# A change to a kernel

A Trainium2 kernel in raw Bass. Each change is traced through the code before it is run; then its result is given, and at the end why.

## The inputs

From the reference program:

~~~python
kernel_name = 'mk_metaformer_d1_conv_nhwc256_r4_1f0901'
~~~

The reference program's inputs, by name, type and shape:

~~~text
x: float32 [1, 128, 32, 64]
L0_conv_protein_pair: float32 [1, 128, 128, 64]
L0_conv_compound_pair: float32 [1, 32, 32, 64]
L0_conv_z_mask: float32 [1, 128, 32, 1]
L0_conv_ln_w: float32 [64]
L0_conv_ln_b: float32 [64]
L0_conv_lnc_w: float32 [32]
L0_conv_lnc_b: float32 [32]
L0_conv_g1_w: float32 [32, 64]
L0_conv_g1_b: float32 [32]
L0_conv_g2_w: float32 [32, 64]
L0_conv_g2_b: float32 [32]
L0_conv_l1_w: float32 [32, 64]
L0_conv_l1_b: float32 [32]
L0_conv_l2_w: float32 [32, 64]
L0_conv_l2_b: float32 [32]
L0_conv_eg_w: float32 [64, 64]
L0_conv_eg_b: float32 [64]
L0_conv_las_w: float32 [64, 32]
L0_conv_las_b: float32 [64]
L0_ffn_W_gat: float32 [64, 16]
L0_ffn_att_src: float32 [4, 4]
L0_ffn_att_dst: float32 [4, 4]
L0_ffn_b_gat: float32 [16]
L0_ffn_ln_gamma: float32 [16]
L0_ffn_ln_beta: float32 [16]
L0_ffn_W1: float32 [4, 64, 128]
L0_ffn_b1: float32 [4, 128]
L0_ffn_W2: float32 [4, 128, 64]
L0_ffn_b2: float32 [4, 64]
L0_ffn_edge_index: int32 [2, 262144]
~~~

## The kernel

This version passes the check below. Parts that the changes do not touch are left out, as marked.

~~~python
from contextlib import ExitStack
import concourse.bass as bass
from concourse import mybir
from concourse.alu_op_type import AluOpType as ALU
F32 = mybir.dt.float32
BF16 = mybir.dt.bfloat16
I32 = mybir.dt.int32
ACT = mybir.ActivationFunctionType
AX = mybir.AxisListType
P = 128
NC = 32
E = 64
C = 32
NODES = P * NC
LAST = NODES - 1
HEADS, EXPERTS = 4, 4
HF = HEADS * EXPERTS
ROW = HF + 2 * HEADS
HIDDEN = 2 * E
EDGES = 262144
EC = EDGES // P
OWNED = NC * NODES
NONE = -1.0e30
FOLDS = (1024, 512, 256, 128)
TAKES = (16, 24, 32, 48)
LIST = FOLDS[-1] + sum(TAKES)
SLOTS = 176
Y2 = P * 8
TAKE23, TAKE4 = 40, 8
W2 = 2 * P + TAKE23 + TAKE4
RPG = 2
FEATS = 8
RPT = P // FEATS
# ... lines 34 to 41 left out
PAIRS_F = EXPERTS * 4
PARTS = (0, 112, 152, SLOTS)
SOMETIMES = (160, 168)
# ... lines 45 to 54 stand in the diff
    def up(self):
        self.n += 1
        return 1
def build(nc, x, pp, comp, edges, early, late, out,
          force_general=False):
    ctx = ExitStack()
    def sb(name, shape, dt=F32):
        return ctx.enter_context(nc.sbuf_tensor(name, shape, dt))
    def sem(name):
        return ctx.enter_context(nc.semaphore(name))
    node_rows = nc.dram_tensor("node_rows", (NODES, ROW), F32, kind="Internal").ap()
# ... lines 66 to 69 left out
    stage_b = sb("stage_b", [P, EXPERTS * NC * E])
    stage_c = sb("stage_c", [P, 6400])
    def carve(region, dt=F32):
        at = [0]
        def take(*shape):
            n = 1
            for d in shape:
                n *= d
            words = n if dt == F32 or dt == I32 else n // 2
            ap = region[:, at[0]:at[0] + words]
            at[0] += words
            assert at[0] <= region.shape[1]
            if dt != F32:
                ap = ap.bitcast(dt)
            if len(shape) == 1:
                return ap
            names = "abcd"[:len(shape)]
            sizes = {c: d for c, d in zip(names, shape)}
            return ap.rearrange(f"p ({' '.join(names)}) -> p {' '.join(names)}", **sizes)
        return take
# ... lines 90 to 95 left out
    a4 = carve(stage_a, I32)
    gen_dst, gen_src = a4(EC), a4(EC)
    gen_keys, gen_plain = (stage_a[:, n * EC:(n + 1) * EC] for n in (2, 3))
    a5 = carve(stage_a[:, 4 * EC:16384])
# ... lines 100 to 104 left out
    payload = a5(HEADS + HF)
    escore, emax, expo = a5(HEADS), a5(HEADS), a5(2, HEADS)
# ... lines 107 to 114 stand in the diff
    b1_ = carve(stage_b)
    sig = b1_(NC, 2 * E)
    ab = b1_(NC, E)
    abT = b1_(8, P)
    nb = b1_(NC, C)
    ab2 = nb.rearrange("p j c -> p (j c)").rearrange("p (c k) -> p c k", k=NC)
    yexp = carve(stage_b)(EXPERTS, NC, E)
    edst, esrc = stage_c[:, 0:EC].bitcast(I32), stage_c[:, EC:2 * EC].bitcast(I32)
    gath = carve(stage_c)(SLOTS, ROW)
    c1b_ = carve(stage_c, BF16)
    feats = c1b_(FEATS, LIST)
    turned_feats = c1b_(P // RPT, LIST)
    c1_ = carve(stage_c[:, FEATS * LIST:SLOTS * ROW])
    coll = c1_(Y2)
    keyi = carve(stage_c[:, FEATS * LIST:], I32)(5, LIST)
    clamped = carve(stage_c[:, SLOTS * ROW:6400])(EC)
# ... lines 131 to 137 left out
    ident = sb("ident", [P, P])
# ... lines 139 to 143 left out
    ones_col = sb("ones_col", [P, P])
    iota_j = sb("iota_j", [P, NC])
    iota_i = sb("iota_i", [P, NC], I32)
# ... lines 147 to 153 stand in the diff
    parts = sb("parts", [3, 2, 4 * E], BF16)
    ones_row = sb("ones_row", [3, P], BF16)
    before = sb("before", [P, EXPERTS, EXPERTS])
    bias1 = sb("bias1", [3, 4 * E])
    beta_mean = sb("beta_mean", [P, EXPERTS])
    early_w, late_w = sb("early_w", [P, EARLY_W]), sb("late_w", [P, LATE_W])
    ew, lw = carve(early_w[:, :]), carve(late_w[:, :])
    wT, lasT = ew(3 * E), ew(E)
    bdz, bdp, bdcp = ew(2, 3 * E), ew(2, E), ew(2, E)
# ... lines 163 to 169 stand in the diff
    xr = sb("xr", [P, 4, XT])
    tT = sb("tT", [P, 2, 4, P])
# ... lines 172 to 177 left out
    rows = sb("rows", [P, NC, ROW])
    last_row = sb("last_row", [P, ROW])
    number_i, outer_i, middle_i, inner_i = (xnT[:, n, :].bitcast(I32) for n in range(4))
    outer_f, middle_f, inner_f, square_f, square_2, square_3, pf = (xnT[:, n, :] for n in range(4, 11))
    work = xn[:, :, :].rearrange("p j e -> p (j e)")
    ccand = stats[:, 0:W3]
    left = clamped
    hp1, hq1 = work[:, 0:1024], work[:, 1024:2048]
    hp2, hq2, hr, fs = (left[:, 512 * n:512 * (n + 1)] for n in range(4))
    hx, fy = work[:, 0:512], work[:, 512:1024]
    hq3, hx1, fx2 = (work[:, 1024 + 256 * n:1280 + 256 * n] for n in range(3))
    hm, hn = left[:, 0:256], left[:, 256:512]
    hb, hz, fw, fc = (left[:, 512 + 128 * n:640 + 128 * n] for n in range(4))
    CLAMPED_TAKES = ((fc, 40), (fw, 16), (fx2, 24), (fy, 32), (fs, 8))
    cidx = work[:, W3:2 * W3].bitcast(I32)
    cdigit = work[:, 0:W3].bitcast(I32)
    hi16, lo16 = work[:, 2 * W3:5 * W3 // 2].bitcast(BF16), work[:, W3:3 * W3 // 2].bitcast(BF16)
# ... lines 195 to 201 left out
    counts = sb("counts", [P, 5])
# ... lines 203 to 216 left out
    odd_i = sb("odd_i", [P, 1], I32)
    count_i = sb("count_i", [P, 64], I32)
# ... lines 219 to 225 stand in the diff
    count_k = bdc[:, :, :, :].rearrange("p a b c -> p (a b c)").bitcast(BF16).rearrange("p (k c) -> p k c", c=REP)
    tgt_ps = bank[7][:, 0:SLOTS]
    digit_ps = [bank[6 + h][:, 0:W3 // 2] for h in range(2)]
    pair_ps = bank[4][:, 0:P]
    per_key_ps = bank[4][:, P:P + 64]
    vec, act_, pe_, pool_ = sem("vec"), sem("act"), sem("pe"), sem("pool")
    x_in, edges_in, comp_in, params_in = (sem(n) for n in ("x_in", "edges_in", "comp_in", "params_in"))
    pp_in = [sem(f"pp_in{n}") for n in range(P // GT)]
    consts = sem("consts")
    bias_made, bias_copied, weights_scaled = sem("bias_made"), sem("bias_copied"), sem("weights_scaled")
    diagonals_zero = sem("diagonals_zero")
    summed, centered, squared, sumsq, normed = sem("summed"), sem("centered"), sem("squared"), sem("sumsq"), sem("normed")
# ... lines 238 to 244 stand in the diff
    x1_ready, xn_centered, xn_squared, xn_sumsq, xn_std, xn_ready, gat_done, rows_ready, rows_stored, last_in = (
        sem(n) for n in ("x1_ready", "xn_centered", "xn_squared", "xn_sumsq", "xn_std", "xn_ready", "gat_done",
                         "rows_ready", "rows_stored", "last_in"))
    keys_ready, keys_counted, feats_ready, feats_stored, feats_in, shown, keys_taken = (
        sem(n) for n in ("keys_ready", "keys_counted", "feats_ready", "feats_stored", "feats_in", "shown",
# ... lines 250 to 252 left out
        sem(n) for n in ("more_ready", "more_summed", "more_known", "gathered_more", "last_gathered"))
    clamped_parts = sem("clamped_parts")
    numbers, row_weights = sem("numbers"), sem("row_weights")
    missing_ready, missing_summed, flag_ready, idx_ready, tails_ready, head_started = (
        sem(n) for n in ("missing_ready", "missing_summed", "flag_ready", "idx_ready", "tails_ready", "head_started"))
    gathered = [sem(f"gathered{n}") for n in range(len(PARTS) - 1)]
    onehots_ready, hist_used, hist_copied, hist_summed, counting_ready = (
        sem(n) for n in ("onehots_ready", "hist_used", "hist_copied", "hist_summed", "counting_ready"))
# ... lines 261 to 267 stand in the diff
    def v3(ap, inner):
        return ap.rearrange("p (a b) -> p a b", b=inner)
    def wide(ap, n):
        return ap.unsqueeze(2).to_broadcast([ap.shape[0], ap.shape[1], n])
    NX, NCP, NPR, NLAS = NC // 2, 1, P // 8, NC // 8
# ... lines 273 to 285 left out
    EARLY = NX + NCP + 8
# ... lines 287 to 295 left out
    def _(sp):
# ... lines 297 to 318 left out
        with sp.If(sp.value_load(flag[0:1, 0:1], min_val=0, max_val=1) > 0):
# ... lines 320 to 324 left out
            sp.wait_ge(gen_written, 16 * EC)
# ... lines 326 to 328 left out
        for n, (a, b) in enumerate(zip(OUT_PARTS, OUT_PARTS[1:])):
# ... lines 330 to 334 left out
        sp.wait_ge(out_stored, 16 * (len(OUT_PARTS) - 1))
    @block.gpsimd
# ... lines 337 to 343 stand in the diff
        g.dma_start(late_w[:, :], late).then_inc(late_in, 16)
        g.memset(ident[:, :], 0.0).then_inc(pool_, t.up())
        g.memset(ones_col[:, :], 1.0).then_inc(pool_, t.up())
        g.memset(ones_row[:, :], 1.0).then_inc(pool_, t.up())
        g.memset(eps[:, 0:1], 1e-6).then_inc(pool_, t.up())
        g.memset(eps[:, 1:2], 1e-5).then_inc(pool_, t.up())
        g.iota(iota_i[:, :], [[1, NC]], base=0, channel_multiplier=0).then_inc(pool_, t.up())
        g.iota(own_i[:, :], [[0, 1]], base=0, channel_multiplier=SLOTS).then_inc(pool_, t.up())
        g.memset(row_block[:, :], 1.0).then_inc(pool_, t.up())
        g.memset(before[:, :, :], 0.0).then_inc(pool_, t.up())
        pool.wait_ge(pool_, t.n)
        g.affine_select(out=ident[:, :], in_=ident[:, :], compare_op=ALU.not_equal, fill=1.0, base=0,
                        pattern=[[-1, P]], channel_multiplier=1).then_inc(pool_, t.up())
        g.tensor_copy(iota_j[:, :], iota_i[:, :]).then_inc(pool_, t.up())
        g.tensor_copy(own[:, :], own_i[:, :]).then_inc(pool_, t.up())
        for e in range(1, EXPERTS):
            g.memset(before[:, e, 0:e], 1.0).then_inc(pool_, t.up())
        pool.wait_ge(pool_, t.n)
        for sign, base in ((1, 0), (-1, FEATS - 1)):
            g.affine_select(out=row_block[:, :], in_=row_block[:, :], compare_op=ALU.is_ge, fill=0.0, base=base,
                            pattern=[[-sign * FEATS, RPT]], channel_multiplier=sign).then_inc(pool_, t.up())
            pool.wait_ge(pool_, t.n)
        pool.wait_ge(row_weights, 1)
        g.tensor_tensor(owner_w[:, :, :], row_w[:, :].unsqueeze(1).to_broadcast([P, RPT, P]), wide(row_block[:, :], P),
                        ALU.mult).then_inc(pool_, t.up())
        pool.wait_ge(pool_, t.n)
        g.tensor_tensor(same_pair[:, :].rearrange("p (u v) -> p u v", v=2),
                        ident[:, 0:P:2].unsqueeze(2).to_broadcast([P, 64, 2]),
                        ident[:, 1:P:2].unsqueeze(2).to_broadcast([P, 64, 2]), ALU.add).then_inc(pool_, t.up())
        g.iota(count_i[:, :], [[1, 64]], base=FIRST_K, channel_multiplier=0).then_inc(pool_, t.up())
# ... lines 374 to 384 stand in the diff
            part = tiles[:, a:a + m, :]
            g.tensor_scalar(tmean[:, a:a + m], tsum[:, a:a + m], 1.0 / E, None, ALU.mult).then_inc(pool_, t.up())
            pool.wait_ge(pool_, t.n)
            g.tensor_tensor(part, xin[:, a:a + m, :] if a < XT else part, wide(tmean[:, a:a + m], E), ALU.subtract) \
# ... lines 389 to 405 stand in the diff
                        ALU.mult).then_inc(masked_ab, 1)
        g.tensor_tensor(ab[:, :, 0:C], ab[:, :, 0:C], wide(mask[:, :], C), ALU.mult).then_inc(masked_ab, 1)
        g.tensor_tensor(sig[:, :, E:2 * E], sig[:, :, E:2 * E], wide(mask[:, :], E), ALU.mult).then_inc(masked_ab, 1)
        pool.wait_ge(blocks_done, 2)
        g.tensor_copy(count_k, count_i[:, :].unsqueeze(2).to_broadcast([P, 64, REP])).then_inc(counting_ready, 1)
        g.memset(gath[:, SOMETIMES[0]:SLOTS, :], 0.0).then_inc(pool_, t.up())
        pool.wait_ge(pool_, t.n)
        pool.wait_ge(rows_stored, 16)
        for n, (a, b) in enumerate(zip(PARTS, PARTS[1:])):
# ... lines 415 to 468 left out
    def _(act):
        a_ = nc.scalar
        t = Tally(act_)
        def square(n):
# ... lines 473 to 476 left out
            a_.activation(v3(squares[n % 2][:, 0:m * E], E), tiles[:, a:a + m, :], ACT.Square).then_inc(squared, 1)
        def copy_turned(n, dst):
            act.wait_ge(turned, n + 1)
            a_.activation(dst, v3(bank[n % 2][:, :], P), ACT.Copy).then_inc(copied, 1)
        def copy_tile(n):
            if n >= 2:
                act.wait_ge(projected, 4 * (n - 1) if n - 2 < 4 else (NX + NCP if n - 2 == 4 else NX + NCP + n - 6))
            copy_turned(n, tT[:, n % 2])
        def sigmoid(n):
            act.wait_ge(projected, n + 1)
            ps = project_bank(n)
            if n < NX:
                a_.activation(sig[:, x_tiles(n), :], v3(ps[:, 0:6 * E], 3 * E)[:, :, E:3 * E], ACT.Sigmoid) \
                    .then_inc(sigmoided, 1)
            else:
# ... lines 492 to 518 stand in the diff
            else:
                if n in (5, 7):
# ... lines 521 to 529 stand in the diff
            act.wait_ge(bank_read, NX + 1)
            act.wait_ge(diagonals_zero, 1)
            for r in range(4):
                for c4 in range(4):
                    ins = a_.activation(bdc[C * c4:C * (c4 + 1), :, c4, r:NC:4],
                                        cpw[C * r:C * (r + 1), :, c4:C:4].rearrange("k t g -> k g t"), ACT.Copy)
            ins.then_inc(bdc_ready, 1)
        def pair_bank(n):
            sigmoid(n)
            k = n - NX - NCP
# ... lines 540 to 546 left out
        for m in range(SHOWS):
# ... lines 548 to 562 left out
            elif m == AT_TURN_NB + 1:
                act.wait_ge(projected, NX + NCP + NPR)
# ... lines 565 to 567 left out
        a_.activation(nstat[:, 2], nstat[:, 1], ACT.Sqrt, bias=eps[:, 1:2], scale=1.0 / E).then_inc(xn_std, 1)
# ... lines 569 to 572 left out
        def gelu(k):
            act.wait_ge(hidden_done, k + 1)
            if k >= 2:
                act.wait_ge(y_done, k - 1)
# ... lines 577 to 591 stand in the diff
            for what in (carry, wgt):
                a_.activation(what[:, :, a:b], what[:, :, a:b], ACT.Exp).then_inc(exps_done, 1)
# ... lines 594 to 604 stand in the diff
        act.wait_ge(flag_ready, 1)
        with act.If(act.value_load(flag[0:1, 0:1], min_val=0, max_val=1) > 0):
            with act.Fori(0, EC) as step:
                act.wait_ge(gen_exp, step + 1)
                a_.activation(expo, expo, ACT.Exp).then_inc(gen_exped, 1)
        act.wait_ge(fin_wanted, 1)
        a_.activation(fin[:, 0:3], fin[:, 0:3], ACT.Exp).then_inc(fin_done, 1)
        act.wait_ge(fin_wanted, 2)
        a_.activation(nstat[:, 2], nstat[:, 1], ACT.Sqrt, bias=eps[:, 1:2], scale=1.0 / HF).then_inc(fin_done, 1)
        act.wait_ge(fin_wanted, 3)
        a_.activation(fin[:, 3], fin[:, 3], ACT.Exp).then_inc(fin_done, 1)
    @block.tensor
    def _(pe):
        p_ = nc.tensor
# ... lines 619 to 623 left out
        def turn(n, sources):
            if n >= 2:
                pe.wait_ge(copied, n - 1)
            for m, src in enumerate(sources):
                mm = p_.transpose(bank[n % 2][:, P * m:P * (m + 1)], src, ident[:, :])
# ... lines 629 to 632 left out
        def project_x(n, b, m):
            for q in range(2):
                if n + q >= 4:
                    pe.wait_ge(bank_read, n + q - 3)
                p_.matmul(v3(project_bank(n + q)[:, 0:6 * E], 3 * E), ones_row[:, :],
                          zbias[:, 0:3 * E].unsqueeze(1).to_broadcast([3, 2, 3 * E]), start=True, stop=False,
                          skip_group_check=True)
            for h in range(2):
                for q in range(2):
                    half = slice(E * q, E * (q + 1))
                    mm = p_.matmul(project_bank(n + q)[:, 3 * E * h:3 * E * (h + 1)], tT[half, b, m + h, :],
# ... lines 644 to 646 left out
        def project_comp(n, b):
            pe.wait_ge(bank_read, n - 3)
            ps = project_bank(n)
            p_.matmul(v3(ps[:, :], E), ones_row[:, :], cbias[:, :].unsqueeze(1).to_broadcast([3, 8, E]),
                      start=True, stop=False, skip_group_check=True)
            for m in range(4):
                mm = p_.matmul(ps[:, 2 * E * m:2 * E * (m + 1)], tT[:, b, m, :], bdcp.rearrange("p a b -> p (a b)"),
                               start=False, stop=True, skip_group_check=True)
            mm.then_inc(projected, 1)
        def project_protein(n, b):
            pe.wait_ge(bank_read, n - 1)
            ps = bank[2 + n % 2]
            p_.matmul(v3(ps[:, :], E), ones_row[:, :], pbias[:, :].unsqueeze(1).to_broadcast([3, 8, E]),
                      start=True, stop=False, skip_group_check=True)
            for m in range(4):
                mm = p_.matmul(ps[:, 2 * E * m:2 * E * (m + 1)], tT[:, b, m, :], bdp.rearrange("p a b -> p (a b)"),
# ... lines 663 to 688 left out
        def blocks(g):
            ps = bank[6 + g // 4][:, P * (g % 4):P * (g % 4 + 1)]
            p_.matmul(ps, abT[:, g, :], bdc[:, g].rearrange("p c j -> p (c j)"), start=True, stop=False,
                      skip_group_check=True)
            for c in range(4):
                mm = p_.matmul(ps[:, NC * c:NC * (c + 1)], ppc[:, 4 * g + c, :], ab[:, :, 4 * g + c], start=False,
# ... lines 695 to 697 left out
        def project_last(m):
# ... lines 699 to 702 left out
            ps = bank[2 + k % 2]
            p_.matmul(v3(ps[:, :], E), ones_row[:, :], zbias[:, 3 * E:4 * E].unsqueeze(1).to_broadcast([3, 8, E]),
                      start=True, stop=False, skip_group_check=True)
            for h in range(2):
                g = 2 * m + h
                mm = p_.matmul(ps[:, 4 * E * h:4 * E * (h + 1)], tT[:, g // 4, g % 4, :],
                               bdlas.rearrange("p a b -> p (a b)"), start=False, stop=True, skip_group_check=True)
            mm.then_inc(projected, 1)
        for m in range(SHOWS):
# ... lines 712 to 717 left out
            for r in range(RPG):
                row = RPG * m + r
                ps, keys = bank[4 + m % 2][:, LIST * r:LIST * (r + 1)], turned_feats[:, row // RPT, :]
                mm = p_.matmul(ps, owner_w[:, row % RPT, :], keys, start=True, stop=True, skip_group_check=True)
# ... lines 722 to 751 left out
        for u in range(NC // 2):
            mm = p_.matmul(bank[6][:, 2 * HF * u:2 * HF * (u + 1)], xnT[:, u, :], wgat2[:, :, :].rearrange("p q f -> p (q f)"),
                           start=True, stop=True, skip_group_check=True)
        mm.then_inc(gat_done, 1)
        def hidden(k):
# ... lines 757 to 759 left out
            for q in range(2):
                mm = p_.matmul(bank[q][:, :], w1s[E * q:E * (q + 1), e, :],
# ... lines 762 to 781 stand in the diff
            for c in range(PAIRS):
                mm = p_.matmul(pair_ps, high[:, :, c], low[:, :, c], start=(b == 0 and c == 0),
                               stop=(b == OHB - 1 and c == PAIRS - 1))
            mm.then_inc(hist_used, 1)
        pe.wait_ge(bank_read, NX + NCP + NPR + NLAS)
        hidden(0)
        for k in range(PAIRS_F):
# ... lines 789 to 796 stand in the diff
                p_.matmul(bank[5][:, 0:len(SOMETIMES)], ones_col[:, :], more[:, :], start=True, stop=True) \
# ... lines 798 to 804 stand in the diff
        pe.wait_ge(more_known, 1)
        p_.matmul(bank[5][:, 0:1], ones_col[:, :], counts[:, 2:3], start=True, stop=False)
        p_.matmul(bank[5][:, 0:1], ones_col[:, :], counts[:, 4:5], start=False, stop=True).then_inc(missing_summed, 1)
        pe.wait_ge(flag_ready, 1)
        with pe.If(pe.value_load(flag[0:1, 0:1], min_val=0, max_val=1) > 0):
            pe.wait_ge(y_copied, PAIRS_F)
            with pe.Fori(0, EC) as step:
                pe.wait_ge(gen_idx, step + 1)
                p_.matmul(bank[0][:, 0:P], dst1.to_broadcast([P, P]), ident[:, :], start=True, stop=True).then_inc(gen_same, 1)
                pe.wait_ge(gen_score, step + 1)
                for h in range(HEADS):
                    mm = p_.matmul(bank[1][:, P * h:P * (h + 1)], escore[:, h:h + 1].to_broadcast([P, P]), ident[:, :],
                                   start=True, stop=True)
                mm.then_inc(gen_others, 1)
# ... lines 819 to 821 left out
    def _(dve):
# ... lines 823 to 838 left out
        def settle():
            dve.wait_ge(vec, t.n)
# ... lines 841 to 870 left out
        v.tensor_scalar(plain_src, esrc, float(LAST), None, ALU.is_lt).then_inc(vec, t.up())
        v.scalar_tensor_tensor(ktmp, edst, float(NODES), esrc, ALU.mult, ALU.add).then_inc(vec, t.up())
        dve.wait_ge(vec, t.n - 1)
        v.scalar_tensor_tensor(plain, edst, float(NODES), plain_src, ALU.is_lt, ALU.mult).then_inc(vec, t.up())
        settle()
# ... lines 876 to 881 stand in the diff
            larger = larger_of[n] if width > FOLDS[-1] else cand1[:, 0:width]
            a, b = source[:, 0:width], source[:, width:2 * width]
            v.tensor_tensor(larger, a, b, ALU.max).then_inc(vec, t.up())
            v.tensor_tensor(smaller_of[n], a, b, ALU.min).then_inc(*((keys_folded, 1) if n == 0 else (vec, t.up())))
            settle()
        def sweep_keys(r, replace):
            taken = FOLDS[-1]
            for n, (take, width) in enumerate(zip(TAKES, FOLDS)):
                if r < take // 8:
                    top = cand1[:, taken + 8 * r:taken + 8 * r + 8]
                    if not replace:
                        v.max(top, smaller_of[n]).then_inc(vec, t.up())
                    elif r < take // 8 - 1:
                        v.match_replace(smaller_of[n], top, smaller_of[n], 0.0).then_inc(vec, t.up())
# ... lines 896 to 902 stand in the diff
        v.reciprocal(xr[:, 1], xr[:, 0]).then_inc(vec, t.up())
        settle()
        v.scalar_tensor_tensor(xr[:, 2], tssq[:, 0:XT], 1.0 / E, xr[:, 1], ALU.mult, ALU.mult).then_inc(vec, t.up())
# ... lines 906 to 908 left out
        dve.wait_ge(std2_x, 1)
# ... lines 910 to 918 stand in the diff
        for k in range(3):
# ... lines 920 to 924 left out
            if k == 0:
                v.tensor_scalar(zbias[:, :], part, ident[0:3, 0:1], None, ALU.mult).then_inc(vec, t.up())
            else:
                v.scalar_tensor_tensor(zbias[:, :], part, ident[0:3, k:k + 1], zbias[:, :], ALU.mult, ALU.add) \
                    .then_inc(vec, t.up())
            settle()
        v.tensor_copy(v3(cbias[:, :], C), v3(zbias[:, 0:2 * E], E)[:, :, 0:C]).then_inc(bias_copied, 1)
        v.tensor_copy(v3(pbias[:, :], C), v3(zbias[:, 0:2 * E], E)[:, :, C:E]).then_inc(bias_copied, 1)
        def make_features():
            outer, middle, inner, top_i = (keyi[:, n] for n in range(1, 5))
            spare = rows[:, :, :].rearrange("p j r -> p (j r)")
            outer_at, middle_at, inner_at = (spare[:, LIST * n:LIST * (n + 1)] for n in range(3))
            spare_i = dslot[:, :, :].rearrange("p h l -> p (h l)")
            mid_i, bottom_i = (spare_i[:, LIST * n:LIST * (n + 1)].bitcast(I32) for n in range(2))
            far = cand2[:, 0:LIST]
            v.memset(feats[:, 4, :], PENALTY).then_inc(vec, t.up())
            settle()
            v.tensor_scalar(keyi[:, 0], cand1[:, :], -1.0, None, ALU.add).then_inc(vec, t.up())
            settle()
            v.tensor_single_scalar(outer, keyi[:, 0], 22, ALU.arith_shift_right).then_inc(vec, t.up())
            for part, by, mask_ in ((middle, 20, 3), (inner, 17, 7)):
                v.tensor_scalar(part, keyi[:, 0], by, mask_, ALU.arith_shift_right, ALU.bitwise_and).then_inc(vec, t.up())
            for part, bits in ((top_i, 0x10000), (mid_i, 0xFF00), (bottom_i, 0xFF)):
                v.tensor_single_scalar(part, keyi[:, 0], bits, ALU.bitwise_and).then_inc(vec, t.up())
            settle()
            for part, digit, centre in ((outer_at, outer, -2.0), (middle_at, middle, -2.0), (inner_at, inner, -4.0)):
                v.tensor_scalar(part, digit, centre, None, ALU.add).then_inc(vec, t.up())
            v.tensor_copy(feats[:, 5], top_i).then_inc(vec, t.up())
            v.tensor_copy(feats[:, 6], mid_i).then_inc(vec, t.up())
            v.tensor_scalar(feats[:, 7], bottom_i, 1.0, None, ALU.add).then_inc(vec, t.up())
            dve.wait_ge(vec, t.n - 3)
            for n, part in enumerate((outer_at, middle_at, inner_at)):
                v.tensor_scalar(feats[:, 1 + n], part, PENALTY, None, ALU.mult).then_inc(vec, t.up())
            v.scalar_tensor_tensor(far, outer_at, PENALTY, outer_at, ALU.mult, ALU.mult).then_inc(vec, t.up())
            for part in (middle_at, inner_at):
                dve.wait_ge(vec, t.n - (1 if part is middle_at else 2))
                v.scalar_tensor_tensor(part, part, PENALTY, part, ALU.mult, ALU.mult).then_inc(vec, t.up())
            settle()
            v.tensor_tensor(far, far, middle_at, ALU.add).then_inc(vec, t.up())
            settle()
            v.tensor_tensor(feats[:, 0], far, inner_at, ALU.add).then_inc(vec, t.up())
            settle()
            v.engine_nop().then_inc(feats_ready, 1)
        def read_bank(n):
            dve.wait_ge(sigmoided, n + 1)
            ps = project_bank(n)
            if n < NX:
                v.tensor_tensor(ab[:, x_tiles(n), :], v3(ps[:, 0:6 * E], 3 * E)[:, :, 0:E], sig[:, x_tiles(n), 0:E],
                                ALU.mult).then_inc(bank_read, 1)
            elif n < NX + NCP:
                v.tensor_tensor(cpw[:, :, :], v3(ps[:, :], E)[:, :, 0:C], psig[:, n % 2], ALU.mult).then_inc(bank_read, 1)
            else:
# ... lines 977 to 1010 stand in the diff
                v.max(dest[:, 8 * r:8 * r + 8], source[:, :]).then_inc(vec, t.up())
# ... lines 1012 to 1016 left out
        def clamped_rest():
            def halves(ap):
                return ap[:, 0:ap.shape[1] // 2], ap[:, ap.shape[1] // 2:]
            def split(larger, smaller, a, b):
                v.tensor_tensor(larger, a, b, ALU.max).then_inc(vec, t.up())
                v.tensor_tensor(smaller, a, b, ALU.min).then_inc(vec, t.up())
            dve.wait_ge(normed, len(groups))
# ... lines 1024 to 1166 left out
        v.tensor_scalar(local[:, :], locali[:, 0], 0.0, None, ALU.is_ge).then_inc(vec, t.up())
# ... lines 1168 to 1170 left out
        v.tensor_reduce(counts[:, 1:2], local[:, :], AX.X, ALU.add).then_inc(vec, t.up())
        settle()
# ... lines 1173 to 1182 stand in the diff
        v.tensor_reduce(per_dst[:, :], seg, AX.X, ALU.add).then_inc(vec, t.up())
        settle()
        v.tensor_scalar(present[:, :], per_dst[:, :], 0.5, None, ALU.is_gt).then_inc(vec, t.up())
        v.tensor_tensor_scan(upto[:, :], ones_col[:, 0:NC], per_dst[:, :], 0.0, ALU.mult, ALU.add).then_inc(vec, t.up())
# ... lines 1187 to 1189 left out
        v.tensor_scalar(tailf[:, :], upto[:, :], counts[:, 1:2], -1.0, ALU.add, ALU.add).then_inc(vec, t.up())
# ... lines 1191 to 1201 left out
        for j in range(NC):
            for h in range(HEADS):
# ... lines 1204 to 1206 left out
                else:
                    dve.wait_ge(dslot_done, HEADS * (j - 1) + h + 1)
# ... lines 1209 to 1215 stand in the diff
            settle()
            v.tensor_scalar(digit, cdigit, float(FIRST_K), None, ALU.add).then_inc(vec, t.up())
# ... lines 1218 to 1494 left out
def laid_out(inputs):
# ... lines 1496 to 1499 left out
    ffn = {n: np.asarray(inputs[f"L0_ffn_{n}"]) for n in ("W_gat", "att_src", "att_dst", "b_gat", "ln_gamma", "ln_beta",
# ... lines 1501 to 1508 left out
    last = conv["las_w"].T
    bias = np.zeros((P, 4 * E), np.float32)
    bias[0:3] = np.concatenate([conv[n] for n in ("l1_b", "l2_b", "g1_b", "g2_b", "eg_b", "las_b")])
    early = np.concatenate([
        np.tile(one, (2, 1)), np.tile(last, (4, 1)), diagonal(one, 2),
        diagonal(np.concatenate([conv["l2_w"].T, conv["g2_w"].T], axis=1), 2),
        diagonal(np.concatenate([conv["l1_w"].T, conv["g1_w"].T], axis=1), 2), diagonal(last, 4),
        np.stack([np.tile(conv["ln_w"], 2), np.tile(conv["ln_b"], 2), np.tile(conv["lnc_w"], 4),
                  np.tile(conv["lnc_b"], 4)], axis=1),
        conv["z_mask"].reshape(P, NC), bias], axis=1)
# ... lines 1519 to 1525 stand in the diff
NAMES = ["x", "protein_pair", "compound_pair", "edge_index", "early", "late"]
# ... lines 1527 to 1538 left out
~~~

## The check

Each version is built for the chip and then run in the instruction-level simulator with its race detector on. The run must end, and the outputs must be finite and agree with the reference within bounds. A version can fail by a data race, a semaphore race, a deadlock, NaN or inf, wrong values, a read of memory that it has not written, or a refusal by the build. The simulator fills memory that was never written with NaN and refuses most reads of bytes that still belong to an earlier tile. The race detector takes semaphore waits and drains, with what follows from them, as order. Queue order serves between TensorE's matmuls and transposes, except in the row-tile case below; on another engine it does not order a compute instruction's write after an earlier compute instruction's read, whatever the distance. It also counts as data races, when nothing orders them, two engines on one PSUM bank and 32-partition quadrant, reads included; two matmuls from different row tiles of one tiling mode into one bank and quadrant; and two Pool instructions in which different Q7 cores both read or both write the same 16 partitions, the cores being counted from each operand's start partition. A wait on an engine's compute instruction covers its earlier compute instructions. Most reads of SBUF or PSUM bytes last written under another tensor's name are refused, padding included.

## Change 1, to the kernel above

~~~diff
--- before.py
+++ after.py
@@ -45,10 +45,11 @@
 OUT_PARTS = (0, 11, 21, NC)
 COUNT_FROM = PAIRS_F - OHB
 KNOW_MORE_AT = COUNT_FROM
-EARLY_W, LATE_W = 3 * E + E + 10 * E + 4 * E + 4 + NC + 4 * E, 7 * HF + EXPERTS * (HIDDEN + E + 2)
+EARLY_W, LATE_W = 3 * E + E + 10 * E + 4 * E + 4 + NC + 4 * E, 7 * HF + EXPERTS * (HIDDEN + 2 * E + 1)
 XT, CT = NC, NC * NC // P
 TILES = XT + CT + P
 GT = 16
+BATCH = 7
 class Tally:
     def __init__(self, sem):
         self.sem, self.n = sem, 0
@@ -107,8 +108,7 @@
     key1, valid1, dst1, rank1, write1 = (a5(1) for _ in range(5))
     gi = carve(stage_a[:, 16384 - 8:16384], I32)(8)
     yscratch = stage_a[:, TILES * E:TILES * E + EC]
-    ktmp, plain_src, plain, dst_next = (stage_b[:, n * EC:(n + 1) * EC] for n in range(4))
-    dst_ok = ktmp
+    ktmp, plain_src, plain, dst_left = (stage_b[:, n * EC:(n + 1) * EC] for n in range(4))
     f1_ = carve(stage_b[:, EC:3 * EC])
     larger_of = [f1_(n) if n > FOLDS[-1] else None for n in FOLDS]
     smaller_of = [f1_(n) for n in FOLDS]
@@ -147,7 +147,7 @@
     own_i = sb("own_i", [P, 1], I32)
     own = sb("own", [P, 1])
     eps = sb("eps", [P, 2])
-    limits = sb("limits", [P, 3])
+    limits = sb("limits", [P, 1])
     zbias = sb("zbias", [3, 4 * E], BF16)
     pbias = sb("pbias", [3, E], BF16)
     cbias = sb("cbias", [3, E], BF16)
@@ -163,7 +163,7 @@
     scaled = early_w[:, 4 * E:4 * E + 10 * E]
     bdlas, affine, mask, bias_in = ew(4, E), ew(4), ew(NC), ew(4 * E)[0:3, :]
     wgat2, att, gat_aff = lw(2, HF), lw(2, HF), lw(3, HF)
-    w1s, w2s, b1s, b2s = lw(EXPERTS, HIDDEN), lw(EXPERTS, E), lw(EXPERTS), lw(EXPERTS)
+    w1s, w2s, b1s, b2r = lw(EXPERTS, HIDDEN), lw(EXPERTS, E), lw(EXPERTS), lw(EXPERTS, E)
     xin = sb("xin", [P, NC, E])
     stats = sb("stats", [P, 5 * TILES])
     tsum, tmean, tssq, tstd, trstd = (stats[:, n * TILES:(n + 1) * TILES] for n in range(5))
@@ -219,7 +219,6 @@
     nclamp = sb("nclamp", [P, NC])
     hid = sb("hid", [P, 2, 4, P])
     hids = [hid, owner_w[:, :, :].rearrange("p a b -> p (a b)").bitcast(F32).rearrange("p (b t n) -> p b t n", b=2, t=4)]
-    yt = tT[:, :, :, :].rearrange("p b t n -> p b (t n)")
     squares = [squares_a, hid[:, :, :, :].rearrange("p b t n -> p (b t n)")]
     hatt = squares_a.rearrange("p (s j f) -> p s j f", s=2, j=NC)
     bank = [ctx.enter_context(nc.psum_tensor(f"bank{n}", [P, 512], F32)) for n in range(8)]
@@ -238,7 +237,7 @@
     std_x, std_rest, rstd, var2_x, std2_x = sem("std_x"), sem("std_rest"), sem("rstd"), sem("var2_x"), sem("std2_x")
     turned, copied, projected, sigmoided, bank_read = sem("turned"), sem("copied"), sem("projected"), \
         sem("sigmoided"), sem("bank_read")
-    limits_set, keys_folded, clamped_ready = (sem(n) for n in ("limits_set", "keys_folded", "clamped_ready"))
+    limits_set, keys_folded = (sem(n) for n in ("limits_set", "keys_folded"))
     masked_ab, bdc_ready, blocks_done, nb_centered, nb_squared, nb_sumsq, nb_std, nb_ready = (
         sem(n) for n in ("masked_ab", "bdc_ready", "blocks_done", "nb_centered", "nb_squared", "nb_sumsq", "nb_std",
                          "nb_ready"))
@@ -261,7 +260,6 @@
     exps_wanted, exps_done, slots_ready, slots_stored, tails_in = (
         sem(n) for n in ("exps_wanted", "exps_done", "slots_ready", "slots_stored", "tails_in"))
     hidden_done, gelued, y_done, y_copied = sem("hidden_done"), sem("gelued"), sem("y_done"), sem("y_copied")
-    yt_copied, y_turned = sem("yt_copied"), sem("y_turned")
     gate_ready, out_last_ready = sem("gate_ready"), sem("out_last_ready")
     fin_wanted, fin_done, out_ready, out_stored = sem("fin_wanted"), sem("fin_done"), sem("out_ready"), sem("out_stored")
     groups = [(0, GT), (GT, GT), (XT, CT)] + [(XT + CT + GT * n, GT) for n in range(P // GT)]
@@ -337,7 +335,7 @@
     def _(pool):
         g = nc.gpsimd
         t = Tally(pool_)
-        for n, value in enumerate((1.0, 0.5 - LAST, NODES - 0.5)):
+        for n, value in enumerate((float(NODES),)):
             g.memset(limits[:, n:n + 1], value).then_inc(limits_set, 1)
         g.iota(number_i, [[1, P]], base=0, channel_multiplier=0).then_inc(numbers, 1)
         g.iota(feat_i[:, 0:1], [[0, 1]], base=0, channel_multiplier=1).then_inc(numbers, 1)
@@ -374,11 +372,6 @@
         pool.wait_ge(pool_, t.n)
         g.memset(per_dst[:, :], 0.0).then_inc(consts, 1)
         g.memset(bdc[:, :, :, :], 0.0).then_inc(diagonals_zero, 1)
-        def clamped_keys():
-            pool.wait_ge(clamped_parts, 1)
-            g.tensor_tensor(clamped, clamped, dst_ok, ALU.mult).then_inc(pool_, t.up())
-            pool.wait_ge(pool_, t.n)
-            g.tensor_tensor(clamped, clamped, dst_next, ALU.mult).then_inc(clamped_ready, 1)
         def center(n):
             a, m = groups[n]
             pool.wait_ge(summed, n + 1)
@@ -389,17 +382,16 @@
                 .then_inc(centered, 1)
         def divide(n):
             a, m = groups[n]
-            pool.wait_ge(rstd, 1 if a < XT else 2)
+            pool.wait_ge(rstd, 1 if a < XT else (2 if n < BATCH else 3))
             pool.wait_ge(squared, n + 1)
             part = tiles[:, a:a + m, :]
             g.tensor_tensor(part, part, wide(trstd[:, a:a + m], E), ALU.mult).then_inc(normed, 1)
-        for which in (range(2), range(2, len(groups))):
-            for n in which:
+        for centers, divides in ((range(2), range(2)), (range(2, BATCH + 2), range(2, BATCH)),
+                                 (range(BATCH + 2, len(groups)), range(BATCH, len(groups)))):
+            for n in centers:
                 center(n)
-            for n in which:
+            for n in divides:
                 divide(n)
-            if which[0] == 0:
-                clamped_keys()
         pool.wait_ge(bank_read, NX)
         pool.wait_ge(params_in, 16)
         g.tensor_tensor(ab2, ab[:, :, C:E].rearrange("p k c -> p c k"), mask[:, :].unsqueeze(1).to_broadcast([P, C, NC]),
@@ -492,27 +484,27 @@
                 if n >= NX + 2:
                     act.wait_ge(bank_read, n - 1)
                 a_.activation(psig[:, n % 2], v3(ps[:, :], E)[:, :, C:E], ACT.Sigmoid).then_inc(sigmoided, 1)
-        act.wait_ge(limits_set, 3)
+        act.wait_ge(limits_set, 1)
         act.wait_ge(edges_in, 32)
-        a_.activation(dst_next, edst, ACT.Identity, bias=limits[:, 0:1])
-        a_.activation(clamped, esrc, ACT.Sign, bias=limits[:, 1:2]).then_inc(act_, t.up())
-        act.wait_ge(keys_ready, 1)
-        a_.activation(dst_ok, edst, ACT.Sign, bias=limits[:, 2:3], scale=-1.0).then_inc(act_, t.up())
-        act.wait_ge(act_, t.n)
-        a_.activation(clamped, clamped, ACT.Relu)
-        a_.activation(dst_ok, dst_ok, ACT.Relu).then_inc(clamped_parts, 1)
+        a_.activation(dst_left, edst, ACT.Relu, bias=limits[:, 0:1], scale=-1.0).then_inc(clamped_parts, 1)
+        act.wait_ge(clamped_parts, 1)
+        a_.activation(yscratch, dst_left, ACT.Sign, accum_out=counts[:, 0:1]).then_inc(keys_counted, 1)
         square(0)
         square(1)
         act.wait_ge(sumsq, 2)
         a_.activation(xr[:, 0], tssq[:, 0:XT], ACT.Sqrt, bias=eps[:, 0:1], scale=1.0 / E).then_inc(std_x, 1)
         act.wait_ge(var2_x, 1)
         a_.activation(xr[:, 3], xr[:, 2], ACT.Sqrt, bias=eps[:, 1:2]).then_inc(std2_x, 1)
-        a_.activation(yscratch, work, ACT.Sign, accum_out=counts[:, 0:1]).then_inc(keys_counted, 1)
-        act.wait_ge(clamped_ready, 1)
-        act.wait_ge(keys_counted, 1)
-        a_.activation(yscratch, clamped, ACT.Sign, accum_out=counts[:, 3:4]).then_inc(keys_counted, 1)
+        split = XT + CT + GT * (BATCH - 3)
+        batches = ((XT, split, BATCH), (split, TILES, len(groups)))
+        def root_of_rest(n):
+            a, b, after = batches[n]
+            act.wait_ge(sumsq, after)
+            a_.activation(tstd[:, a:b], tssq[:, a:b], ACT.Sqrt, bias=eps[:, 1:2], scale=1.0 / E).then_inc(std_rest, 1)
         for n in range(2, len(groups)):
             square(n)
+            if n == BATCH + 1:
+                root_of_rest(0)
             if n == 2:
                 copy_tile(0)
                 copy_tile(1)
@@ -521,9 +513,7 @@
                     copy_tile((n - 1) // 2)
                 for m in range(2):
                     sigmoid(2 * (n - 3) + m)
-        act.wait_ge(sumsq, len(groups))
-        a_.activation(tstd[:, XT:TILES], tssq[:, XT:TILES], ACT.Sqrt, bias=eps[:, 1:2], scale=1.0 / E) \
-            .then_inc(std_rest, 1)
+        root_of_rest(1)
         copy_tile(4)
         copy_tile(5)
         def compound_diagonals():
@@ -577,15 +567,10 @@
             for q in range(2):
                 a_.activation(hids[k % 2][:, q].rearrange("p t n -> p (t n)"), bank[q][:, :], ACT.Gelu,
                               bias=b1s[:, k // 4:k // 4 + 1]).then_inc(gelued, 1)
-        def copy_yt(k):
-            act.wait_ge(y_done, k + 1)
-            if k >= 2:
-                act.wait_ge(y_turned, k - 1)
-            a_.activation(yt[:, k % 2], bank[2][:, :], ACT.Identity, bias=b2s[:, k // 4:k // 4 + 1]).then_inc(yt_copied, 1)
         def copy_y(k):
             e, b = k // 4, k % 4
-            act.wait_ge(y_turned, k + 1)
-            a_.activation(yexp[:, e, 8 * b:8 * b + 8, :], v3(bank[3][:, :], E), ACT.Copy).then_inc(y_copied, 1)
+            act.wait_ge(y_done, k + 1)
+            a_.activation(yexp[:, e, 8 * b:8 * b + 8, :], v3(bank[2 + k % 2][:, :], E), ACT.Copy).then_inc(y_copied, 1)
         def exponentials(n):
             a, b = PARTS[n], PARTS[n + 1]
             act.wait_ge(exps_wanted, n + 1)
@@ -594,11 +579,7 @@
         for k in range(PAIRS_F):
             gelu(k)
             if k >= 1:
-                copy_yt(k - 1)
-            if k >= 2:
-                copy_y(k - 2)
-        copy_yt(PAIRS_F - 1)
-        copy_y(PAIRS_F - 2)
+                copy_y(k - 1)
         copy_y(PAIRS_F - 1)
         for n in range(len(PARTS) - 1):
             exponentials(n)
@@ -762,20 +743,17 @@
                                xnT[E * q:E * (q + 1), 4 * b:4 * b + 4, :].rearrange("p t n -> p (t n)"), start=True, stop=True)
             mm.then_inc(hidden_done, 1)
         def expert_out(k):
-            if k >= 1:
-                pe.wait_ge(yt_copied, k)
+            if k >= 2:
+                pe.wait_ge(y_copied, k - 1)
+            ps = bank[2 + k % 2]
+            p_.matmul(v3(ps[:, :], E), ones_col[0:1, :], b2r[0:1, k // 4, :].unsqueeze(1).to_broadcast([1, 8, E]),
+                      start=True, stop=False, skip_group_check=True)
             pe.wait_ge(gelued, 2 * k + 2)
-            for q in range(2):
-                mm = p_.matmul(bank[2][E * q:E * (q + 1), :], w2s[:, k // 4, :],
-                               hids[k % 2][:, q].rearrange("p t n -> p (t n)"), start=True, stop=True, skip_group_check=True)
+            for m in range(4):
+                for q in range(2):
+                    mm = p_.matmul(ps[:, E * (2 * m + q):E * (2 * m + q + 1)], hids[k % 2][:, q, m, :], w2s[:, k // 4, :],
+                                   start=False, stop=True, skip_group_check=True)
             mm.then_inc(y_done, 1)
-        def turn_back(k):
-            if k >= 1:
-                pe.wait_ge(y_copied, k)
-            pe.wait_ge(yt_copied, k + 1)
-            for m in range(4):
-                mm = p_.transpose(bank[3][:, P * m:P * (m + 1)], yt[:, k % 2, P * m:P * (m + 1)], ident[:, :])
-            mm.then_inc(y_turned, 1)
         def histogram(b):
             pe.wait_ge(onehots_ready, b + 1)
             high, low = (onehot[:, b % 2, h].rearrange("p k (a c) -> p (k a) c", a=2) for h in range(2))
@@ -789,8 +767,6 @@
             if k < PAIRS_F - 1:
                 hidden(k + 1)
             expert_out(k)
-            if k >= 1:
-                turn_back(k - 1)
             if k == KNOW_MORE_AT:
                 pe.wait_ge(more_ready, 1)
                 pe.wait_ge(keys_taken, SHOWS)
@@ -798,7 +774,6 @@
                     .then_inc(more_summed, 1)
             if k >= COUNT_FROM:
                 histogram(k - COUNT_FROM)
-        turn_back(PAIRS_F - 1)
         pe.wait_ge(hist_copied, 1)
         p_.matmul(per_key_ps, same_pair[:, :], histo[:, :], start=True, stop=True).then_inc(hist_summed, 1)
         pe.wait_ge(missing_ready, 1)
@@ -876,6 +851,8 @@
         v.scalar_tensor_tensor(work, ktmp, 1.0, plain, ALU.add, ALU.mult).then_inc(keys_ready, 1)
         total(0)
         total(1)
+        dve.wait_ge(clamped_parts, 1)
+        v.scalar_tensor_tensor(left, esrc, float(LAST), dst_left, ALU.is_ge, ALU.mult).then_inc(vec, t.up())
         dve.wait_ge(keys_ready, 1)
         for n, width in enumerate(FOLDS):
             source = work if n == 0 else larger_of[n - 1]
@@ -896,7 +873,9 @@
                 taken += take
             settle()
         dve.wait_ge(keys_folded, 1)
-        sweep_keys(0, False)
+        dve.wait_ge(params_in, 16)
+        v.tensor_scalar(scaled, scaled, affine[:, 0:1], None, ALU.mult).then_inc(weights_scaled, 1)
+        v.tensor_scalar(bdlas, bdlas, affine[:, 2:3], None, ALU.mult).then_inc(weights_scaled, 1)
         total_sq(0)
         total_sq(1)
         dve.wait_ge(std_x, 1)
@@ -910,9 +889,6 @@
         v.reciprocal(xr[:, 3], xr[:, 3]).then_inc(vec, t.up())
         settle()
         v.tensor_tensor(trstd[:, 0:XT], xr[:, 1], xr[:, 3], ALU.mult).then_inc(rstd, 1)
-        dve.wait_ge(params_in, 16)
-        v.tensor_scalar(scaled, scaled, affine[:, 0:1], None, ALU.mult).then_inc(weights_scaled, 1)
-        v.tensor_scalar(bdlas, bdlas, affine[:, 2:3], None, ALU.mult).then_inc(weights_scaled, 1)
         dve.wait_ge(bias_made, 1)
         v.tensor_tensor(bias1[:, :], bank[7][0:3, 0:4 * E], bias_in[:, :], ALU.add).then_inc(vec, t.up())
         settle()
@@ -977,34 +953,44 @@
                 m = n - NX - NCP
                 v.tensor_tensor(ppc[:, :, 8 * m:8 * m + 8].rearrange("p c i -> p i c"), v3(ps[:, :], E)[:, :, 0:C],
                                 psig[:, n % 2], ALU.mult).then_inc(bank_read, 1)
-        sweep_keys(0, True)
+        split = XT + CT + GT * (BATCH - 3)
+        batches = ((XT, split), (split, TILES))
+        def reciprocal_of_rest(n):
+            a, b = batches[n]
+            dve.wait_ge(std_rest, n + 1)
+            v.reciprocal(trstd[:, a:b], tstd[:, a:b]).then_inc(rstd, 1)
         total(3)
-        sweep_keys(1, False)
-        sweep_keys(1, True)
         total(4)
         total_sq(2)
-        sweep_keys(2, False)
-        sweep_keys(2, True)
         for n in range(5, len(groups)):
             total(n)
             total_sq(n - 2)
+            if n == BATCH + 2:
+                reciprocal_of_rest(0)
             read_bank(2 * n - 10)
             read_bank(2 * n - 9)
-            if n == 5:
-                sweep_keys(3, False)
-                sweep_keys(3, True)
-                sweep_keys(4, False)
-                sweep_keys(4, True)
-                sweep_keys(5, False)
-            elif n == 6:
-                make_features()
         total_sq(len(groups) - 2)
         total_sq(len(groups) - 1)
+        reciprocal_of_rest(1)
         for n in range(NX - 4, NX):
             read_bank(n)
-        dve.wait_ge(std_rest, 1)
-        v.reciprocal(trstd[:, XT:TILES], tstd[:, XT:TILES]).then_inc(rstd, 1)
-        for n in range(NX, EARLY):
+        sweep_keys(0, False)
+        sweep_keys(0, True)
+        sweep_keys(1, False)
+        read_bank(NX)
+        sweep_keys(1, True)
+        sweep_keys(2, False)
+        read_bank(NX + 1)
+        sweep_keys(2, True)
+        sweep_keys(3, False)
+        sweep_keys(3, True)
+        read_bank(NX + 2)
+        sweep_keys(4, False)
+        sweep_keys(4, True)
+        sweep_keys(5, False)
+        read_bank(NX + 3)
+        make_features()
+        for n in range(NX + 4, EARLY):
             read_bank(n)
         def merge(source, dest, between):
             for r in range(SLOTS // 8):
@@ -1173,10 +1159,8 @@
         for n, slots in enumerate(SOMETIMES):
             v.tensor_scalar(more[:, n:n + 1], counts[:, 1:2], float(slots), None, ALU.is_gt) \
                 .then_inc(*((more_ready, 1) if slots == SOMETIMES[-1] else (vec, t.up())))
+        dve.wait_ge(keys_counted, 1)
         v.tensor_tensor(counts[:, 2:3], counts[:, 0:1], counts[:, 1:2], ALU.subtract).then_inc(vec, t.up())
-        dve.wait_ge(keys_counted, 2)
-        settle()
-        v.tensor_tensor(counts[:, 2:3], counts[:, 2:3], counts[:, 3:4], ALU.add).then_inc(vec, t.up())
         every_j = tgt_ps.unsqueeze(1).to_broadcast([P, NC, SLOTS])
         v.tensor_tensor(seg, every_j, wide(iota_j[:, :], SLOTS), ALU.is_equal).then_inc(seg_ready, 1)
         dve.wait_ge(seg_ready, 1)
@@ -1209,7 +1193,7 @@
                     v.scalar_tensor_tensor(dslot[:, h], seg[:, j, :], a_dst, dslot[:, h], ALU.mult, ALU.add) \
                         .then_inc(dslot_done, 1)
         clamped_rest()
-        v.tensor_scalar(cidx, ccand, -1.0, None, ALU.add).then_inc(vec, t.up())
+        v.tensor_scalar(cidx, ccand, -1.0, float(NODES), ALU.mult, ALU.add).then_inc(vec, t.up())
         settle()
         for digit, (op, by) in ((hi16, (ALU.arith_shift_right, 6)), (lo16, (ALU.bitwise_and, 63))):
             v.tensor_single_scalar(cdigit, cidx, by, op).then_inc(vec, t.up())
@@ -1519,7 +1503,8 @@
     every = [np.broadcast_to(ffn[n].reshape(1, HF), (P, HF)) for n in ("att_src", "att_dst", "b_gat", "ln_gamma", "ln_beta")]
     late = np.concatenate([
         diagonal(ffn["W_gat"], 2), *every, np.tile(ffn["W1"].transpose(1, 0, 2).reshape(E, EXPERTS * HIDDEN), (2, 1)),
-        ffn["W2"].transpose(1, 0, 2).reshape(HIDDEN, EXPERTS * E), ffn["b1"].T, np.tile(ffn["b2"].T, (2, 1))], axis=1)
+        ffn["W2"].transpose(1, 0, 2).reshape(HIDDEN, EXPERTS * E), ffn["b1"].T,
+        np.broadcast_to(ffn["b2"].reshape(1, EXPERTS * E), (P, EXPERTS * E))], axis=1)
     arrays = {"x": inputs["x"], "protein_pair": inputs["L0_conv_protein_pair"], "compound_pair": inputs["L0_conv_compound_pair"],
               "edge_index": inputs["L0_ffn_edge_index"], "early": early, "late": late}
     return {f"in_{n}": np.ascontiguousarray(a) for n, a in arrays.items()}
~~~

### Trace

1. Hunks in diff order.
- Constants: `LATE_W` grows, `BATCH = 7` is new.
- Carves: `dst_next` becomes `dst_left` in `stage_b`, and `dst_ok` goes.
- `limits` shrinks to one column.
- `b2s` becomes `b2r`, and `yt` goes.
- Semaphores `clamped_ready`, `yt_copied` and `y_turned` go.
- Pool: one `limits` memset, `clamped_keys` removed, centers and divides regrouped into three batches.
- ACT: new `dst_left` and count, `root_of_rest` in two parts, `copy_yt` removed, `copy_y` reads `bank[2 + k % 2]`.
- PE: `expert_out` writes banks 2 and 3 directly, `turn_back` removed.
- DVE: new write of `left`, weight scaling moved up, `sweep_keys` and `make_features` moved after the x banks, two reciprocals.
- DVE: count arithmetic shortened, and `cidx` decoded as NODES minus the value.
- Host: `b2` is broadcast.

2. Widths. The `late` carve takes 7·HF for `wgat2`, `att` and `gat_aff`, then 4·128 (`w1s`), 4·64 (`w2s`), 4 (`b1s`) and 4·64 (`b2r`). That is 7·HF + 4·257, and `HIDDEN + 2 * E + 1` = 257. The host concatenation has the same order and widths, so it fits.

3. The clamped key. ACT writes `dst_left` = Relu(4096 − edst) and increments `clamped_parts`. It waits on that and then takes Sign with `accum_out=counts[:, 0:1]`. DVE waits `clamped_parts` before `left` = (esrc ≥ LAST)·dst_left. A valid dst gives 1..4096, and `cidx` = −c + 4096 gives the dst back. `dve.wait_ge(keys_counted, 1)` covers the counter read. The values are consistent.

4. Does the batching deadlock? `split` = 32 + 8 + 16·4 = 104, so groups 2..6 form the first batch. Pool centers 2..8, then waits `rstd` 2. DVE posts that at n = 9, after total(8), total_sq(6) and read_bank(7). ACT needs `centered` 9 for square(8), which follows Pool center(8) and DVE total(8). It then needs `sumsq` 7 for `root_of_rest(0)`, which total_sq(6) supplies in the n = 8 trip. read_bank(7) needs `sigmoided` 8. ACT issues sigmoids 2(n−3) and 2(n−3)+1 at trip n, so 6 and 7 come at trip 6. The last batch needs `rstd` 3 for divides 7 and up. DVE posts it after the final total_sq, for which Pool centers 9..10 come before those divides. No cycle appears in the printed lines.

5. Expert banks. `expert_out(k)` writes `bank[2 + k % 2]` after `y_copied` ≥ k−1. For k = 2 that means copy_y(0) has finished with bank 2; for k = 15 it means copy_y(13) has finished with bank 3. ACT reads after `y_done` k+1. The bias matmul has `start=True` over the whole bank and the eight others accumulate onto it. The Trainium skill's PSUM page says the first matmul clears the bits of bank × quadrants and later ones add, which is the intended effect. Its output spans 128 partitions and 512 columns, so nothing stays uncovered. ACT's order gelu(k), copy_y(k−1) matches PE's hidden(k+1), expert_out(k). This place closes.

6. The sweeps: which bytes do they use, and who owns those bytes at the new time? `f1_ = carve(stage_b[:, EC:3 * EC])` starts at word 2048 of `stage_b`.
- `larger_of`: 1024 at 2048..3072, 512 at 3072..3584, 256 at 3584..3840.
- `smaller_of[0]`: 3840..4864.
- `smaller_of[1]`: 4864..5376.
- `smaller_of[2]`: 5376..5632.
- `smaller_of[3]`: 5632..5760.

The convolution carve on the same tensor starts at word 0.
- `sig = b1_(NC, 2 * E)`: 0..4096.
- `ab = b1_(NC, E)`: 4096..6144.
- `abT`: 6144..7168.
- `nb`: 7168..8192.

So `smaller_of[0]` covers the last two rows of `sig` and the first twelve rows of `ab`. The other three lists cover `ab` rows 12 to 25.

7. Before the change, sweeps 0, 1 and 2 ran before any `read_bank`, and sweeps 3..5 ran after only read_bank(0) and (1). `smaller_of[0]` is used only for r < 2, `[1]` for r < 3, `[2]` for r < 4 and `[3]` for r < 6. The remaining sweeps therefore touched only 5376..5760 (ab rows 20 to 25), and the early x banks write four rows of `ab`. Which rows they are depends on `x_tiles`, which is left out.

8. After the change the order is `for n in range(NX - 4, NX): read_bank(n)` and then `sweep_keys(0, False)`. With NX = 16, groups n = 5..10 give read_bank(0..11), and the tail gives 12..15. Each x bank does `v.tensor_tensor(ab[:, x_tiles(n), :], ...)` on two tiles, and sixteen banks make up the 32 rows. All of words 4096..6144 are then products, and 3840..4096 are sigmoids. The folded keys are gone when `v.max(top, smaller_of[n])` first reads them. That gives wrong candidates, and `v.match_replace(smaller_of[n], top, smaller_of[n], 0.0)` puts zeros into `ab`.

9. Is anything reported sooner than the comparison of outputs? read_bank(15) takes `bank_read` to 16. Pool holds `pool.wait_ge(bank_read, NX)` and `params_in`, then reads `ab[:, :, C:E]` for `ab2`. It then masks in place, `g.tensor_tensor(ab[:, :, 0:C], ab[:, :, 0:C], ...)` and `sig[:, :, E:2 * E]`. DVE at that time runs sweep_keys(0, False), reading 3840..5760, and sweep_keys(0, True), writing the same words. Between read_bank(15) and read_bank(16), DVE's printed waits are its own settles. read_bank(NX) waits only `sigmoided` 17, which does not name Pool's masking.

10. Can another path order them? Pool's wait on `bank_read` 16 covers DVE instructions up to read_bank(15), and the sweeps come after that point. In the other direction, DVE would need `masked_ab` or a consequence of it before sweep 0, and no such wait stands in the printed lines there. The in-place write of `ab` by Pool against the DVE reads and `match_replace` writes at words 4096..5760 is unordered on every schedule. The Trainium skill's overview treats the engines as independent processors, with unsynchronised access to one memory a real hazard.

11. Could the foreign-bytes rule come first? Both carves are views of the one tensor `stage_b`, and the bytes have been written under that name. Reading the `ab` values as keys is therefore not refused. They are finite numbers, so no NaN arises at that point.

12. Remaining places. `dst_left` at 6144..8192 overlaps `abT` and `nb`. DVE's read of it precedes the folds and so `bank_read`, and ACT's Sign read precedes the sigmoids on its queue, which `sigmoided` waits cover. The scaling moved up still follows `params_in`.

13. Forecast. Two faults share a cause: sweeps placed after `ab` and `sig` have taken over the folded lists. Wrong keys would show only at the final comparison, whereas the unordered Pool masking against the DVE sweeps is there on every schedule and is met first. A data race on `stage_b` is expected.

Verdict before the run: it fails with a data race (chance of passing: 3 in 100).

### Result

The version failed with a data race.

~~~text
RaceCondition: Single-core race (core 0)
READ(stage_b) without proper synchronization with prior op WRITE(stage_b) which is DVE instruction #95, but this READ is only synchronized with DVE instructions through #93.
Prior Instruction I-2705 : DVE TensorTensor wait:S[sigmoided]>=13 out=[dt.float32@stage_b_set+5632:[[8192, 128], [128, 2], [1, 64]]] in=[dt.float32@bank2_set:[[512, 128], [192, 2], [1, 64]], dt.float32@stage_b_set+3072:[[8192, 128], [256, 2], [1, 64]]] op=AluOpType.mult  update:S[bank_read]++1
Current Instruction I-2715 : DVE Max out=[dt.float32@cand1_set+200:[[248, 128], [1, 8]]] in=[dt.float32@stage_b_set+5632:[[8192, 128], [1, 128]]]  update:S[vec]++1
~~~

## Trying a fix

Steps 6 and 8: I-2715's `Max` at `stage_b_set+5632` reads `smaller_of[3]`, which I-2705, `read_bank(12)`, overwrote in `ab`. Waiting would keep lost keys. The lists need bytes outside `sig` and `ab`; `work` holds 2048 words, they take 1920, and the sweeps can stay late.

~~~diff
--- before.py
+++ after.py
@@ -112,5 +112,4 @@
     f1_ = carve(stage_b[:, EC:3 * EC])
     larger_of = [f1_(n) if n > FOLDS[-1] else None for n in FOLDS]
-    smaller_of = [f1_(n) for n in FOLDS]
     b1_ = carve(stage_b)
     sig = b1_(NC, 2 * E)
@@ -181,4 +180,6 @@
     outer_f, middle_f, inner_f, square_f, square_2, square_3, pf = (xnT[:, n, :] for n in range(4, 11))
     work = xn[:, :, :].rearrange("p j e -> p (j e)")
+    f2_ = carve(work)
+    smaller_of = [f2_(n) for n in FOLDS]
     ccand = stats[:, 0:W3]
     left = clamped
@@ -860,5 +861,7 @@
             a, b = source[:, 0:width], source[:, width:2 * width]
             v.tensor_tensor(larger, a, b, ALU.max).then_inc(vec, t.up())
+            settle()
             v.tensor_tensor(smaller_of[n], a, b, ALU.min).then_inc(*((keys_folded, 1) if n == 0 else (vec, t.up())))
+            dve.wait_ge(keys_folded, 1)
             settle()
         def sweep_keys(r, replace):
~~~

The lists leave `stage_b`, so no x bank or Pool mask touches them. Fold 0 writes its minimum exactly over its first input, after the maximum has finished; the `keys_folded` wait then frees the second half for the later lists. The change removed the only printed ACT reader of the keys. The risk is a left-out early user of `xn`, or a second fault hidden so far; a pass is likely. Chance of passing: 77 in 100.

The patched version passed the check.

The run confirms that the lists in `work` clear the race and that the outputs agree; the patched version was not run on a chip. It is a cure, and the late sweeps stay. "overwrote" holds for half the list: I-2705 wrote 5632..5696 of 5632..5760. The new `keys_folded` wait is more than needed, since the next trip's `settle()` already covers the earlier minimum. The forecast's doubt about `xn` rested on left-out lines.

## Why change 1 failed

The deciding rule is the checker's, shown in the message: DVE queue order does not order a read after an earlier write, and a wait or an explicit drain has to cover the write. None between `read_bank(12)` and the first sweep does. In the starting kernel sweeps 0 to 2 ran before any `read_bank`, and the rest after only banks 0 and 1.

A chip would be harmed: the keys are lost whatever the timing. Not run on a chip.

The trace in hindsight. Steps 6 to 8 decided it; their word ranges, row counts and sweep counts recount correctly. The pair named was another one.

Step 13 is false in the end of "the unordered Pool masking against the DVE sweeps is there on every schedule and is met first", and in "Wrong keys would show only at the final comparison": the race report on the lost keys came sooner, DVE against DVE. Step 9 looked at DVE's waits only after `read_bank(15)`, and so missed that no wait covers `read_bank(12)` before the first `v.max`.

The Pool pair of steps 9 and 10 follows from the printed code but was not reported. The patched version does not have it, since its sweeps leave the words of `ab` and `sig`.

Step 7 left `x_tiles` open; the message settles one case: bank 12 writes rows 24 and 26. The passing run bears out steps 4 and 5 for the simulator.

To carry over. When a change moves the reads of a scratch list later on an engine's queue, compare the list's word range with every buffer carved from the same tensor that is now written before those reads. If they overlap and that write stands ahead of the reads on the same queue, the overlapped words are lost and no wait mends it. If they do not, a wait or an explicit drain must still cover the list's own last write before the first read, same engine included.
